# A change to a kernel

A Trainium2 kernel in raw Bass. Each change is traced through the code before it is run; then its result is given, and at the end why.

## The inputs

From the reference program:

~~~python
kernel_name = 'mk_flamingo_gated_d1_seqx_r4_4e4fe0'
~~~

The reference program's inputs, by name, type and shape:

~~~text
x: float32 [2, 1024, 256]
ctx_768: float32 [2, 64, 192]
g_xattn: float32 [1]
g_ffn: float32 [1]
L0_xattn_g_x: float32 [256]
L0_xattn_b_x: float32 [256]
L0_xattn_g_c: float32 [192]
L0_xattn_b_c: float32 [192]
L0_xattn_Wq: float32 [256, 1024]
L0_xattn_Wk: float32 [192, 1024]
L0_xattn_Wv: float32 [192, 1024]
L0_xattn_Wo: float32 [1024, 256]
L0_ffn_router_w: float32 [256, 8]
L0_ffn_router_b: float32 [8]
L0_ffn_w1: float32 [8, 256, 512]
L0_ffn_b1: float32 [8, 512]
L0_ffn_w2: float32 [8, 512, 256]
L0_ffn_b2: float32 [8, 256]
L0_ffn_sw1: float32 [2, 256, 512]
L0_ffn_sb1: float32 [2, 512]
L0_ffn_sw2: float32 [2, 512, 256]
L0_ffn_sb2: float32 [2, 256]
~~~

## The kernel

This version passes the check below. Parts that the changes do not touch are left out, as marked.

~~~python
import numpy as np
import concourse.bass as bass
from concourse import mybir
from contextlib import ExitStack
F32 = mybir.dt.float32
F32R = mybir.dt.float32r
I32 = mybir.dt.int32
U32 = mybir.dt.uint32
ALU = mybir.AluOpType
ACT = mybir.ActivationFunctionType
AX = mybir.AxisListType
P = 128
BATCH, SEQ, D = 2, 1024, 256
TOK = BATCH * SEQ
NT = TOK // P
TPB = SEQ // P
KD = D // P
H, DH, CTX, CDIM = 16, 64, 64, 192
# ... lines 19 to 21 left out
E, S, HID = 8, 2, 512
HC = HID // P
SHC = S * HC
# ... lines 25 to 30 stand in the diff
EARLY = 6
PAIRS = SHC // 2
# ... lines 33 to 37 left out
GROUPS = ((0, 4), (4, 8), (8, NT))
# ... lines 39 to 42 left out
NAME_TILES = (E - 1) * NT + SLOT_TILES
NAME = 3
IN_FLIGHT = 4
# ... lines 46 to 48 left out
def build(nc, x, ctx, g_xattn, g_ffn, g_x, b_x, g_c, b_c, Wq, Wk, Wv, Wo,
          router_w, router_b, w1, b1, w2, b2, sw1, sb1, sw2, sb2, out):
    st = ExitStack()
    with st:
        def sb(name, shape, dt=F32):
            return st.enter_context(nc.sbuf_tensor(name, shape, dt))
        def sem(name):
            return st.enter_context(nc.semaphore(name))
# ... lines 57 to 62 stand in the diff
        AT_X = 0
        AT_COLS = AT_X + NT * D
        AT_Y = AT_COLS + 2 * KD * SUB
        AT_YT = AT_Y + 2 * KC * INNER
        AT_W = AT_YT + KD * TOK
        AT_SW = AT_W + 2 * W_WORDS
        AT_STEP = AT_SW + 4 * SW_WORDS
# ... lines 70 to 76 left out
        def at_words(name, shape, word, dt=F32):
            return nc.alloc_sbuf_tensor_at(name, shape, dt, offset=origin + 4 * word)
# ... lines 79 to 85 left out
        A = split("A", [P, BATCH, KD, HJ], AT_W, AT_W + A_WORDS)
        VW = split("VW", [P, BATCH, NPAIR, D], AT_W + 2 * A_WORDS, AT_W + 3 * A_WORDS)
        w1_raw = at_words("w1_raw", [P, E, KD, HID], AT_W)
        w1_s = split("w1", [P, E, KD, HID], AT_W + W_WORDS, AT_W)
        w2_raw = at_words("w2_raw", [P, E, HC, D], AT_W2)
# ... lines 91 to 96 stand in the diff
        wv_sb = at_words("wv_sb", [P, KC, INNER], AT_Y + KC * INNER)
        wq_sb = at_words("wq_sb", [P, KD, INNER], AT_YT)
        wo_sb = at_words("wo_sb", [P, NPAIR, D], AT_YT + KD * INNER)
        b2_split = at_words("b2_split", [COPIES * GAP, D], AT_Y, F32R)
        def row_of(word, specs):
            got = []
            for name, shape, dt in specs:
                got.append(at_words(name, shape, word, dt))
                word += int(np.prod(shape[1:]))
                word = -(-word // 8) * 8
            return got, word
        (ctx_sb, cn, cnT, kbd, wqT), end = row_of(AT_W + 2 * A_WORDS, [
            ("ctx_sb", [P, CDIM], F32), ("cn", [P, CDIM], F32), ("cnT", [P, KC, P], F32),
            ("kbd", [P, NPAIR, BATCH, P], F32), ("wqT", [P, NPAIR, KD, P], F32)])
        assert end <= AT_W + 4 * A_WORDS
        (Eb0, Eb1, half_sum, zbuf, xn_raw, xn_hi, xn_lo, pt_hi, pt_lo, ybuf, yTb, vbd), scratch = row_of(AT_STEP, [
# ... lines 113 to 115 left out
            ("ybuf", [P, 2, D], F32), ("yTb", [P, 2, KD, P], F32), ("vbd", [P, NPAIR, BATCH, P], F32)])
        Eb = (Eb0, Eb1)
        NVEC, NCVEC = SHC + 2 * KD + E * HC, 2 * KC
# ... lines 119 to 125 stand in the diff
             ("before", [P, P], F32),
             ("iota_e_i", [P, E], I32), ("iota_tile_i", [P, NT], I32), ("iota_slot_i", [P, SLOT_TILES], I32),
             ("iota_e", [P, E], F32), ("iota_tile", [P, NT], F32), ("iota_slot", [P, SLOT_TILES], F32),
# ... lines 129 to 138 stand in the diff
             ("mv1", [P, NT, 2], F32), ("ve1", [P, NT], F32), ("ra", [P, NT], F32), ("rq", [P, NT], F32),
             ("rb", [P, NT], F32), ("r1", [P, NT], F32), ("mx", [P, 2, H], F32), ("sm", [P, 2, H], F32),
             ("rinv", [P, 2, H], F32), ("lg", [P, 2, E], F32), ("v8", [P, 2, 8], F32), ("i8", [P, 2, 8], U32)])
        assert AT_W2 <= scratch and end <= END, (scratch, end, END)
        run_t, run_e = ((run_a0, run_a1), (run_b0, run_b1)), (run_e0, run_e1)
# ... lines 144 to 148 left out
        early = shared_buffers("early", AT_COLS, AT_STEP)
        SUB_WORDS = 2 * KD * SUB + 4 * SUB + 2 * HT_WORDS
        late = shared_buffers("late", AT_W + W_WORDS, AT_W + W_WORDS + 2 * KD * SUB)
        final = shared_buffers("final", AT_W + W_WORDS + SUB_WORDS, AT_W2)
# ... lines 153 to 162 stand in the diff
        ident = sb("ident", [P, P])
        vec_col, cvec_col = sb("vec_col", [P, NVEC]), sb("cvec_col", [CK, NCVEC])
# ... lines 165 to 167 left out
        b1_col = vec_col[:, NVEC - E * HC:]
        b1_cur = sb("b1_cur", [P, 2, HC])
# ... lines 170 to 180 left out
        emap = sb("emap", [P, SLOT_TILES], I32)
# ... lines 182 to 195 left out
        consts, consts_a, counters, zeros_ready, names_filled, rows_zeroed, b2_hi, b2_ready = (
# ... lines 197 to 219 left out
        sw_hi_ready, sw_ready, w1_hi_ready, w1_ready, w2_hi_ready, w2_ready = (
            sem(n) for n in ("sw_hi_ready", "sw_ready", "w1_hi_ready", "w1_ready", "w2_hi_ready", "w2_ready"))
        tables_ready, rank_read, runs_ready = sem("tables_ready"), sem("rank_read"), sem("runs_ready")
        route, chosen_ready, count_psum, dif_ready, ex_ready, pos_ready, routed_all = (
            sem(n) for n in ("route", "chosen_ready", "count_psum", "dif_ready", "ex_ready", "pos_ready", "routed_all"))
        first_pair_used = sem("first_pair_used")
        cols_hi, cols_ready, comb_hi, comb_ready, comb_turned, cur_ready, sh_psum, sh_raw, sh_hi, sh_lo, acc_psum, acc_free = (
            sem(n) for n in ("cols_hi", "cols_ready", "comb_hi", "comb_ready", "comb_turned", "cur_ready", "sh_psum", "sh_raw",
                             "sh_hi", "sh_lo", "acc_psum", "acc_free"))
        names_ready, weights_kept, scattered = sem("names_ready"), sem("weights_kept"), sem("scattered")
        pair_summed, summed = sem("pair_summed"), sem("summed")
# ... lines 231 to 236 stand in the diff
        y_stored = [sem(f"y_stored{i}") for i in range(2)]
        bias_psum = sem("bias_psum")
        out_ready, out_stored = sem("out_ready"), sem("out_stored")
# ... lines 240 to 245 left out
        def at(t):
            return bass.ds(t, 1)
        def peeled(t):
            return isinstance(t, int)
# ... lines 250 to 262 left out
        def attention(eng, step, before={}):
# ... lines 264 to 274 left out
        SW_PIECES = LOOP1 - LOOP0
# ... lines 276 to 285 left out
        HALVES = (range(0, PAIRS // 2), range(PAIRS // 2, PAIRS))
# ... lines 287 to 311 stand in the diff
        GROUPS_OUT = (3, 0, 1, 2)
        assert EARLY * TPS == 3 * GROUP_OUT
        def group(g):
            return slice(g * GROUP_OUT, (g + 1) * GROUP_OUT)
        def tiles_before(s, par):
            return (s // 2) * 16 if peeled(s) else (s - par) * 8
        @block.sync
        def _(sp):
# ... lines 320 to 342 left out
            sp.wait_ge(zeros_ready, 3)
# ... lines 344 to 350 stand in the diff
                        sp.dma_start(bias_rows[first:first + BIAS_ROWS, :].bitcast(F32),
# ... lines 352 to 359 left out
            sp.wait_ge(s_psum, NT)
# ... lines 361 to 380 stand in the diff
            for g in GROUPS_OUT:
                for i in range(TOPK):
# ... lines 383 to 395 left out
        def _(pool):
# ... lines 397 to 400 left out
            nc.gpsimd.affine_select(out=ident[:, :], in_=ones[:, :], compare_op=ALU.is_equal, fill=0.0, base=0,
                                    pattern=[[-1, P]], channel_multiplier=1).then_inc(consts, 1)
            nc.gpsimd.affine_select(out=before[:, :], in_=ones[:, :], compare_op=ALU.is_gt, fill=0.0, base=0,
                                    pattern=[[1, P]], channel_multiplier=-1).then_inc(consts, 1)
            nc.gpsimd.memset(kbd[:, :, :, :], 0.0).then_inc(kv_zeroed, 1)
            pool.wait_ge(cmv_ready, 1)
            nc.gpsimd.tensor_scalar(vec[:, :], mvc[:, 1:2], EPS, None, ALU.add).then_inc(cve_ready, 1)
            pool.wait_ge(cve_ready, 1)
# ... lines 409 to 415 stand in the diff
                nc.gpsimd.iota(named[:, k, :, 1:2].bitcast(I32), [[P, NT], [1, 1]], base=k * TOK, channel_multiplier=1
                               ).then_inc(names_ready, 1)
            nc.gpsimd.memset(comb_s[:, :, :, :].bitcast(F32), 0.0).then_inc(counters, 1)
            nc.gpsimd.memset(bias_rows[:, :].bitcast(F32), 0.0).then_inc(counters, 1)
            nc.gpsimd.memset(no_names[:, :, 0:1], 0.0).then_inc(zeros_ready, 1)
            nc.gpsimd.memset(no_names[:, :, 2:3], 0.0).then_inc(zeros_ready, 1)
            nc.gpsimd.iota(no_names[:, :, 1:2].bitcast(I32), [[1, NAME_TILES], [1, 1]], base=TOPK * TOK,
                           channel_multiplier=NAME_TILES).then_inc(zeros_ready, 1)
            def twice_first(n_group):
                first, end = GROUPS[n_group]
# ... lines 426 to 432 left out
            def twice_last(n_group):
                first, end = GROUPS[n_group]
# ... lines 435 to 450 left out
            def step(i, par, has, fixed, turn=False):
# ... lines 452 to 520 left out
            def gather(s):
                pool.wait_ge(table_loaded[s % IN_FLIGHT], 16 * (s // IN_FLIGHT + 1))
# ... lines 523 to 533 stand in the diff
                                             ysl[:, s % 2, :], None).then_inc(y_stored[s % 2], 16)
            for kept in y_kept:
# ... lines 536 to 546 stand in the diff
        def _(act):
            for n, v in enumerate((g_c, b_c)):
# ... lines 549 to 560 left out
            for k in range(KC):
                nc.scalar.activation(cnT[0:CK, k, :], bank[0][0:CK, k * P:(k + 1) * P], ACT.Identity,
                                     bias=bc_col[:, k:k + 1], scale=gc_col[:, k:k + 1]).then_inc(cnt_ready, 1)
            def blocks(dst, n, src, scale):
# ... lines 565 to 567 left out
                for a in range(2):
                    rows = slice(a * DH, (a + 1) * DH)
# ... lines 570 to 603 left out
            def step(i, par, has, fixed, turn=False):
# ... lines 605 to 626 left out
                if has(i + 3):
# ... lines 628 to 630 left out
                    for k in range(KD):
                        last = nc.scalar.activation(xn_raw[:, q, k, :], bank[0][:, k * P:(k + 1) * P], ACT.Identity,
                                                    bias=bx_col[:, k:k + 1], scale=gx_col[:, k:k + 1])
# ... lines 634 to 670 left out
            def activations(j, buffers):
                _, stage, _ = buffers
                for u in range(2):
                    last = nc.scalar.activation(stage[:, j % 2, u, :], bank[2 + j][:, u * SUB:(u + 1) * SUB], ACT.Gelu,
                                                bias=sb1_col[:, 2 * j + u:2 * j + u + 1])
# ... lines 676 to 724 left out
            def turned(s, par):
                act.wait_ge(xt_psum, s + 1)
                nc.scalar.activation(xsT_hi[:, :, :], bank[par][:, 0:D].rearrange("p (k n) -> p k n", k=KD), ACT.Copy
                                     ).then_inc(xt_hi, 1)
            def output(s, par):
                act.wait_ge(ye_psum, s + 1)
                if not peeled(s) or s >= 2:
# ... lines 732 to 748 stand in the diff
                                                bias=b1_cur[:, par, m:m + 1])
# ... lines 750 to 759 stand in the diff
            shared(EARLY, late)
            shared(LAST, final)
        @block.tensor
        def _(pe):
# ... lines 764 to 838 left out
            def step(i, par, has, fixed, turn=False):
# ... lines 840 to 914 left out
                def output(parts, start, stop):
                    b = i // TPB
                    n = 0
                    for p_part, v_part in parts:
                        for c in range(NPAIR):
                            last = nc.tensor.matmul(bank[1][:, 0:D], p_part[:, c, :],
                                                    v_part[:, at(b), c, :].rearrange("p b n -> p (b n)"),
                                                    start=start and n == 0, stop=stop and n == NPAIR - 1)
                            n += 1
                    return last
# ... lines 925 to 987 left out
            def project(c, buffers, with_bias=True, with_later=False, acc=ACC, bias=None, ahead=None):
                products, hT_h, hT_l, add_bias = projection(buffers, acc)
                turn, slot = bias or (c, 0)
# ... lines 991 to 1030 left out
            products, hT_h, hT_l, _ = projection(early, ACC)
# ... lines 1032 to 1048 left out
            shared_step(SPLIT, early)
# ... lines 1050 to 1057 stand in the diff
                last.then_inc(xt_psum, 1)
            def give(s, par, u):
                pe.wait_ge(ht_lo, s + 1)
                if not peeled(s) or s >= 2:
                    pe.wait_ge(ye_ready, s - 1)
                n, e = 0, expert(u)
                for h_part, w_part in ((hr_hi, w2_s[0]), (hr_hi, w2_s[1]), (hr_lo, w2_s[0])):
                    for m in range(HC):
                        last = nc.tensor.matmul(bank[6 + par][:, 0:D], h_part[:, par, m, :],
                                                w_part[:, at(e), m, :].rearrange("p e n -> p (e n)"),
# ... lines 1068 to 1073 stand in the diff
                pe.wait_ge(sh_hi, last_early * PAIRS + (j + 1))
                return products(j, hT_h, sw2_s, start=(j == 0))
# ... lines 1076 to 1089 left out
            def left_of_last_early(s):
                if s == 0:
                    last_hi(3)
# ... lines 1093 to 1103 stand in the diff
                                                w_part[:, at(e), k, :].rearrange("p e n -> p (e n)"),
# ... lines 1105 to 1133 stand in the diff
            hidden(LAST, final)
            pe.wait_ge(ye_ready, SLOT_TILES)
# ... lines 1136 to 1139 left out
        def _(dve):
# ... lines 1141 to 1148 left out
                                    ).then_inc(cn_ready, 1)
            TABLES = 11
# ... lines 1151 to 1157 stand in the diff
                nc.vector.tensor_copy(iota_e[:, :], iota_e_i[:, :]).then_inc(tables_ready, 1)
                nc.vector.tensor_copy(iota_tile[:, :], iota_tile_i[:, :]).then_inc(tables_ready, 1)
                nc.vector.tensor_copy(iota_slot[:, :], iota_slot_i[:, :]).then_inc(tables_ready, 1)
                dve.wait_ge(tables_ready, TABLES - 1)
                nc.vector.tensor_scalar(first_row[:, :], iota_e[:, :], float(TOK), None, ALU.mult).then_inc(tables_ready, 1)
# ... lines 1163 to 1178 left out
            def fold_rest(half):
                for n in FOLD_HALVES[half]:
# ... lines 1181 to 1183 left out
                    part = [a[:, :, k, c * P:(c + 2) * P].rearrange("p b (c n) -> p c b n", c=2) for a in A]
# ... lines 1185 to 1207 left out
            def step(i, par, has, fixed, turn=False):
                q = 1 - par
                scores = psum[:, (2 + 2 * par) * BANK:(4 + 2 * par) * BANK].rearrange("p (h j) -> p h j", h=H)
                def rows():
# ... lines 1212 to 1300 left out
            def link(ins):
                count[0] += 1
                ins.then_inc(route, 1)
                dve.wait_ge(route, count[0])
# ... lines 1305 to 1309 left out
            def hidden_rest(c, j, buffers):
                _, stage, (hT_h, hT_l) = buffers
                dve.wait_ge(sh_hi, c * PAIRS + (j + 1))
                pair = slice(2 * j, 2 * j + 2)
                nc.vector.tensor_tensor(hT_l[:, pair, :], stage[:, j % 2, :, :], hT_h[:, pair, :].bitcast(F32),
                                        ALU.subtract).then_inc(sh_lo, 1)
# ... lines 1316 to 1417 left out
            upto = run_t[1][1][:, PADT:, :]
# ... lines 1419 to 1431 stand in the diff
                                             prob[:, k, :].unsqueeze(2).broadcast_to([P, NT, E]), ALU.mult))
            link(nc.vector.tensor_tensor(place[:, :, :], ohp[:, 0, :, :], ohp[:, 1, :, :], ALU.add))
            link(nc.vector.memset(comb[:, :, :], 1.0))
# ... lines 1435 to 1450 stand in the diff
                add_shared(1, t, acc_free)
            def w2_rest(e):
                dve.wait_ge(w2_hi_ready, W2_SPLIT.index(e) + 1)
                nc.vector.tensor_tensor(w2_s[1][:, e, :, :], w2_raw[:, e, :, :], w2_s[0][:, e, :, :].bitcast(F32),
                                        ALU.subtract).then_inc(w2_ready, 1)
# ... lines 1456 to 1482 left out
            def turned(s, par):
                dve.wait_ge(xt_hi, s + 1)
                nc.vector.tensor_tensor(xsT_lo[:, :, :], bank[par][:, 0:D].rearrange("p (k n) -> p k n", k=KD),
                                        xsT_hi[:, :, :].bitcast(F32), ALU.subtract).then_inc(xt_lo, 1)
            def hidden_left(s, par):
# ... lines 1488 to 1506 stand in the diff
            expert, fetch = experts(dve)
            fetch(0, 0)
# ... lines 1509 to 1515 stand in the diff
                dve.wait_ge(got[g], 16 * TOPK)
                nc.vector.tensor_tensor(y_got[0][:, group(g), :], y_got[0][:, group(g), :], y_got[1][:, group(g), :],
                                        ALU.add).then_inc(pair_summed, 1)
                dve.wait_ge(pair_summed, n + 1)
                nc.vector.tensor_tensor(xs_all[:, group(g), :], xs_all[:, group(g), :], y_got[0][:, group(g), :],
                                        ALU.add).then_inc(summed, 1)
# ... lines 1522 to 1553 left out
~~~

## The check

Each version is built for the chip and then run in the instruction-level simulator with its race detector on. The run must end, and the outputs must be finite and agree with the reference within bounds. A version can fail by a data race, a semaphore race, a deadlock, NaN or inf, wrong values, a read of memory that it has not written, or a refusal by the build. The simulator fills memory that was never written with NaN and refuses most reads of bytes that still belong to an earlier tile.

## Change 1, to the kernel above

~~~diff
--- before.py
+++ after.py
@@ -25,6 +25,10 @@
 TOPK = 2
 SLOT_TILES = TOK * TOPK // P + E - 1
 SLOTS = SLOT_TILES * P
+DOUBLES = (TOK * TOPK // P - E) // 2
+SINGLES = SLOT_TILES - 2 * DOUBLES
+DOUBLE0 = 6
+SINGLE1 = DOUBLE0 + 2 * DOUBLES
 SUB = 256
 TPS = SUB // P
 NSUB = TOK // SUB
@@ -57,6 +61,7 @@
         psum = st.enter_context(nc.psum_tensor("psum", [P, 8 * BANK], F32))
         bank = [psum[:, i * BANK:(i + 1) * BANK] for i in range(8)]
         y_rows = nc.dram_tensor("y_rows", [TOK, D], F32, kind="Internal").ap()
+        sw_lo_kept = nc.dram_tensor("sw_lo_kept", [P, 2 * S * KD * HID], F32, kind="Internal").ap()
         names = nc.dram_tensor("names", [NAME_TILES * P, NAME], F32, kind="Internal").ap()
         y_tok = nc.dram_tensor("y_tok", [TOPK * TOK + NAME_TILES * P, D], F32, kind="Internal").ap()
         HT_WORDS, W_WORDS, SW_WORDS = SHC * SUB, E * HC * D, S * KD * HID
@@ -91,6 +96,7 @@
         w2_s = split("w2", [P, E, HC, D], AT_W2_HI, AT_W2)
         sw_raw = at_words("sw_raw", [P, 2 * SW_WORDS], AT_SW + 2 * SW_WORDS)
         sw_s = split("sw", [P, 2 * SW_WORDS], AT_SW, AT_SW + 2 * SW_WORDS)
+        w1_cur = at_words("w1_cur", [P, 2, 2, KD, HID], AT_SW + 2 * SW_WORDS, F32R)
         sw1_s = [v[:, 0:SW_WORDS].rearrange("p (s k n) -> p s k n", s=S, k=KD) for v in sw_s]
         sw2_s = [v[:, SW_WORDS:].rearrange("p (m n) -> p m n", m=SHC) for v in sw_s]
         wk_sb = at_words("wk_sb", [P, KC, INNER], AT_Y)
@@ -119,7 +125,7 @@
         PADT, PADE = RANK_TILES // 2, E // 2
         (vec_rows, cvec_rows, b2_rows, st1, ones, before, iota_e_i, iota_tile_i, iota_slot_i,
          iota_e, iota_tile, iota_slot, oh, chosen, run_a0, run_a1, run_b0, run_b1, run_e0, run_e1, full_tile, tiles_e,  tot, place, picked, pos_f, passed,
-         emap_f, first_row, unused, moved, moved_f, val, idx, prob, dif, ex, den, mv1, ve1, ra, rq, rb, r1, mx, sm, rinv, lg, v8, i8), end = row_of(scratch, [
+         emap_f, first_row, unused, two_u, ends_s, moved, moved_f, val, idx, prob, dif, ex, den, mv1, ve1, ra, rq, rb, r1, mx, sm, rinv, lg, v8, i8), end = row_of(scratch, [
              ("vec_rows", [NVEC, P], F32), ("cvec_rows", [NCVEC, CK], F32),
              ("b2_rows", [COPIES * GAP, D], F32),
              ("st1", [P, NT, 6], F32), ("ones", [P, P], F32),
@@ -129,10 +135,10 @@
              ("oh", [P, TOPK, NT, E], F32), ("chosen", [P, NT, E], F32),
              ("run_a0", [P, PADT + RANK_TILES, E], F32), ("run_a1", [P, PADT + RANK_TILES, E], F32),
              ("run_b0", [P, PADT + RANK_TILES, E], F32), ("run_b1", [P, PADT + RANK_TILES, E], F32),
-             ("run_e0", [P, PADE + E], F32), ("run_e1", [P, PADE + E], F32),
+             ("run_e0", [P, 2, PADE + E], F32), ("run_e1", [P, 2, PADE + E], F32),
              ("full_tile", [P, E, NT], F32), ("tiles_e", [P, E], F32),
              ("tot", [P, NT, E], F32), ("place", [P, NT, E], F32), ("picked", [P, TOPK, NT, E], F32),
-             ("pos_f", [P, TOPK, NT], F32), ("passed", [P, SLOT_TILES, E - 1], F32), ("emap_f", [P, SLOT_TILES], F32), ("first_row", [P, E], F32), ("unused", [P, E], F32),
+             ("pos_f", [P, TOPK, NT], F32), ("passed", [P, SLOT_TILES, E - 1], F32), ("emap_f", [P, SLOT_TILES], F32), ("first_row", [P, E], F32), ("unused", [P, 2, E], F32), ("two_u", [P, E], F32), ("ends_s", [P, E], F32),
              ("moved", [P, SLOT_TILES, E - 1], F32), ("moved_f", [P, SLOT_TILES], F32),
              ("val", [P, NT, TOPK], F32), ("idx", [P, NT, TOPK], F32), ("prob", [P, TOPK, NT], F32),
              ("dif", [P, NT], F32), ("ex", [P, NT], F32), ("den", [P, NT], F32),
@@ -153,10 +159,18 @@
         y_got = [at_words(f"y_got{i}", [P, NT, D], AT_W + i * NT * D) for i in range(2)]
         assert 2 * NT * D <= W_WORDS and SUB_WORDS + 2 * KD * SUB <= W_WORDS
         assert 4 * SUB + 2 * HT_WORDS <= W_WORDS
-        (hs, hr, xsl, xsT_hi, xsT_lo, ysl, hr_hi, hr_lo), end = row_of(AT_STEP, [
+        (hs, hr, xsl, xsT_hi, xsT_lo, ysl, hr_hi, hr_lo, xsT2_lo), end = row_of(AT_STEP, [
             ("hs", [P, HID], F32), ("hr", [P, HC, P], F32), ("xsl", [P, 2, D], F32),
             ("xsT_hi", [P, KD, P], F32R), ("xsT_lo", [P, KD, P], F32R), ("ysl", [P, 2, D], F32),
-            ("hr_hi", [P, 2, HC, P], F32R), ("hr_lo", [P, 2, HC, P], F32R)])
+            ("hr_hi", [P, 2, HC, P], F32R), ("hr_lo", [P, 2, HC, P], F32R), ("xsT2_lo", [P, KD, 2 * P], F32R)])
+        AT_HS, AT_HR = AT_STEP, AT_STEP + HID
+        AT_XST = AT_HR + HC * P + 2 * D
+        AT_HR_HI = AT_XST + 2 * KD * P + 2 * D
+        xsl2 = at_words("xsl2", [P, 2, D], AT_HS)
+        hr2 = at_words("hr2", [P, 2, 2 * P], AT_HR)
+        xsT2_hi = at_words("xsT2_hi", [P, KD, 2 * P], AT_XST, F32R)
+        hr2_hi = at_words("hr2_hi", [P, HC, 2 * P], AT_HR_HI, F32R)
+        hr2_lo = at_words("hr2_lo", [P, HC, 2 * P], AT_HR_HI + 2 * HC * P, F32R)
         PAIR_WORDS = 2 * SUB
         assert 2 * D == PAIR_WORDS and 2 * KD * P == PAIR_WORDS and HID + HC * P == 4 * SUB
         assert end <= AT_W2
@@ -231,6 +245,9 @@
         table_loaded = [sem(f"table_loaded{i}") for i in range(IN_FLIGHT)]
         got = [sem(f"got{i}") for i in range(NT // GROUP_OUT)]
         xsl_loaded = [sem(f"xsl_loaded{i}") for i in range(2)]
+        xsl2_loaded = [sem(f"xsl2_loaded{i}") for i in range(2)]
+        half_used, sw_kept, sw_back = (sem(n) for n in ("half_used", "sw_kept", "sw_back"))
+        w1_moved = [sem(f"w1_moved{i}") for i in range(2)]
         xt_psum, xt_hi, xt_lo, b1_ready, h_psum, h_ready, ht_psum, ht_raw, ht_hi, ht_lo, ye_psum, ye_ready = (
             sem(n) for n in ("xt_psum", "xt_hi", "xt_lo", "b1_ready", "h_psum", "h_ready", "ht_psum", "ht_raw", "ht_hi",
                              "ht_lo", "ye_psum", "ye_ready"))
@@ -287,25 +304,31 @@
         FIRST_PARTS = (range(0, 1), range(1, 4), range(4, 5), range(5, 7), range(7, 2 * PAIRS))
         def turn_of(c):
             return c - len(LATER)
-        ROUTED0 = 5
-        ROUTED1 = SLOT_TILES - 2
-        UNROLL = 8
-        assert (ROUTED1 - ROUTED0) % UNROLL == 0 and UNROLL % IN_FLIGHT == 0
+        assert DOUBLE0 % 2 == 0 and DOUBLES % 2 == 0 and 2 < DOUBLE0 < SINGLES
+        def entry(s):
+            return s if s < DOUBLE0 else s + SINGLES - DOUBLE0 if s < SINGLE1 else s - 2 * DOUBLES
+        def tile_of(d):
+            return 2 * d + DOUBLE0
+        def wide(d):
+            return 2 <= d < DOUBLES and d % 2 == 0
+        HS_TURNS = DOUBLE0
         def experts(eng):
             regs = [eng.alloc_register(f"expert{n}") for n in range(IN_FLIGHT)]
-            def fetch(s, u):
-                eng.load(regs[u % IN_FLIGHT], emap[0:1, at(s)])
-            return (lambda u: eng.snap(regs[u % IN_FLIGHT], min_val=0, max_val=E - 1)), fetch
-        def routed(eng, step, before={}):
-            for s in range(ROUTED0):
+            def fetch(n, q):
+                eng.load(regs[n % IN_FLIGHT], emap[0:1, at(q)])
+            return (lambda n: eng.snap(regs[n % IN_FLIGHT], min_val=0, max_val=E - 1)), fetch
+        def routed(eng, step, double, before={}):
+            for s in range(DOUBLE0):
                 if s in before:
                     before[s]()
-                step(s, s % 2, s)
-            with eng.Fori(0, (ROUTED1 - ROUTED0) // UNROLL) as j:
-                for u in range(UNROLL):
-                    step(j * UNROLL + (u + ROUTED0), (u + ROUTED0) % 2, u + ROUTED0)
-            for s in range(ROUTED1, SLOT_TILES):
-                step(s, s % 2, s)
+                step(s, s % 2)
+            double(0, 0, tile_of(0), 0)
+            with eng.Fori(0, DOUBLES // 2 - 1) as j:
+                for u in range(2):
+                    double(None, 1 - u, j * 4 + tile_of(1 + u), j)
+            double(DOUBLES - 1, 1, tile_of(DOUBLES - 1), DOUBLES // 2 - 1)
+            for s in range(SINGLE1, SLOT_TILES):
+                step(s, s % 2)
         LAST = NSUB - 1
         assert LAST == EARLY + 1
         ACC, LAST_ACC = 6, 2
@@ -344,7 +367,7 @@
             sp.dma_start(names.rearrange("(p j) c -> p j c", p=P), no_names[:, :, :]).then_inc(names_filled, 16)
             def move_rows():
                 sp.wait_ge(b2_ready, 1)
-                sp.wait_ge(counters, 5)
+                sp.wait_ge(counters, 6)
                 for b in range(BLOCKS):
                     for n in range(COPIES):
                         first = b * GAP + n * BIAS_ROWS
@@ -361,20 +384,43 @@
             sp.dma_start(w1_raw[:, :, :, :], w1.rearrange("e (k p) n -> p e k n", p=P)).then_inc(ld_w1, 16)
             for t in range(NT - 4, NT):
                 keep_y(t)
+            sp.wait_ge(sw_ready, SW_PIECES)
+            sp.dma_start(sw_lo_kept[:, :], sw_s[1][:, :].bitcast(F32)).then_inc(sw_kept, 16)
             sp.wait_ge(routed_all, 1)
             sp.wait_ge(pos_ready, TOPK * len(RANKED))
             sp.wait_ge(names_filled, 16)
             sp.dma_start(w2_raw[:, :, :, :], w2.rearrange("e (m p) n -> p e m n", p=P)).then_inc(ld_w2, 16)
+            double_expert = sp.alloc_register("double_expert")
+            def move_weights(d):
+                sp.load(double_expert, emap[0:1, entry(tile_of(d)):entry(tile_of(d)) + 1])
+                e = sp.snap(double_expert, min_val=0, max_val=E - 1)
+                for n in range(2):
+                    sp.dma_start(w1_cur[:, d % 2, n, :, :].bitcast(F32),
+                                 w1_s[n][:, at(e), :, :].rearrange("p a k n -> p (a k) n").bitcast(F32)
+                                 ).then_inc(w1_moved[d % 2], 16)
             sp.wait_ge(scattered, 16 * TOPK * NT)
             regs = [sp.alloc_register(f"names{n}") for n in range(IN_FLIGHT)]
             for s in range(SLOT_TILES):
                 n = s % IN_FLIGHT
                 if s >= IN_FLIGHT:
                     sp.wait_ge(xt_psum, s - IN_FLIGHT + 1)
-                sp.load(regs[n], name_tile[0:1, s:s + 1])
+                sp.load(regs[n], name_tile[0:1, entry(s):entry(s) + 1])
                 row = sp.snap(regs[n], min_val=0, max_val=NAME_TILES - 1)
                 sp.dma_start(table[:, s, :], name_tiles[at(row)].rearrange("a p c -> p (a c)")
                              ).then_inc(table_loaded[n], 16)
+                if s == DOUBLE0 - 1:
+                    sp.wait_ge(ht_psum, 1)
+                    sp.wait_ge(sw_kept, 16)
+                    sp.wait_ge(w1_ready, E)
+                    move_weights(0)
+                    move_weights(1)
+                d = (s - DOUBLE0) // 2
+                if 2 <= d < DOUBLES and s % 2 == 1:
+                    sp.wait_ge(h_psum, tile_of(d - 1))
+                    move_weights(d)
+                if s == SINGLE1 + 1:
+                    sp.wait_ge(h_psum, SINGLE1)
+                    sp.dma_start(sw_s[1][:, :].bitcast(F32), sw_lo_kept[:, :]).then_inc(sw_back, 16)
             sp.wait_ge(ye_psum, SLOT_TILES)
             sp.wait_ge(y_stored[0], 16 * ((SLOT_TILES + 1) // 2))
             sp.wait_ge(y_stored[1], 16 * (SLOT_TILES // 2))
@@ -409,7 +455,8 @@
             nc.gpsimd.tensor_tensor(rc[:, :], vec[:, :], minus_half[:, 0:1], ALU.pow).then_inc(crc_ready, 1)
             nc.gpsimd.iota(iota_e_i[:, :], [[1, E]], base=0, channel_multiplier=0).then_inc(counters, 1)
             nc.gpsimd.iota(iota_tile_i[:, :], [[P, NT]], base=0, channel_multiplier=0).then_inc(counters, 1)
-            nc.gpsimd.iota(iota_slot_i[:, :], [[1, SLOT_TILES]], base=0, channel_multiplier=0).then_inc(counters, 1)
+            nc.gpsimd.iota(iota_slot_i[:, 0:SINGLES], [[1, SINGLES]], base=0, channel_multiplier=0).then_inc(counters, 1)
+            nc.gpsimd.iota(iota_slot_i[:, SINGLES:], [[1, 2 * DOUBLES]], base=0, channel_multiplier=0).then_inc(counters, 1)
             for k in range(TOPK):
                 nc.gpsimd.iota(named[:, k, :, 0:1].bitcast(I32), [[P, NT], [1, 1]], base=0, channel_multiplier=1
                                ).then_inc(names_ready, 1)
@@ -523,11 +570,20 @@
                 if s == 0:
                     pool.wait_ge(sh_lo, (EARLY - 1) * PAIRS + 1)
                     pool.wait_ge(first_pair_used, 1)
-                if s >= 2:
+                d = (s - DOUBLE0) // 2
+                if wide(d):
+                    if d == 2:
+                        pool.wait_ge(ht_psum, HS_TURNS)
+                    else:
+                        pool.wait_ge(xt_psum, s - 3)
+                elif 3 <= d < DOUBLES:
+                    pool.wait_ge(xt_psum, s - 3)
+                elif s >= 2:
                     pool.wait_ge(xt_psum, s - 1)
-                nc.gpsimd.indirect_dma_start(xsl[:, s % 2, :], None, y_rows,
+                into, loaded = (xsl2, xsl2_loaded) if wide(d) else (xsl, xsl_loaded)
+                nc.gpsimd.indirect_dma_start(into[:, s % 2, :], None, y_rows,
                                              bass.IndirectOffsetOnAxis(ap=table[:, s, 0:1].bitcast(I32), axis=0)
-                                             ).then_inc(xsl_loaded[s % 2], 16)
+                                             ).then_inc(loaded[s % 2], 16)
             def scatter(s):
                 pool.wait_ge(ye_ready, s + 1)
                 nc.gpsimd.indirect_dma_start(y_tok, bass.IndirectOffsetOnAxis(ap=table[:, s, 1:2].bitcast(I32), axis=0),
@@ -536,11 +592,34 @@
                 pool.wait_ge(kept, 16 * NT // 2)
             gather(0)
             gather(1)
-            for s in range(SLOT_TILES):
+            for s in range(DOUBLE0):
+                gather(s + 2)
+                if s >= 3:
+                    scatter(s - 3)
+            gather(DOUBLE0 + 2)
+            gather(DOUBLE0 + 3)
+            scatter(DOUBLE0 - 3)
+            for n in range(2):
+                gather(tile_of(2) + n)
+            scatter(DOUBLE0 - 2)
+            for n in range(2):
+                gather(tile_of(3) + n)
+            scatter(DOUBLE0 - 1)
+            for d in range(1, DOUBLES):
+                if d + 3 < DOUBLES:
+                    for n in range(2):
+                        gather(tile_of(d + 3) + n)
+                if d == DOUBLES - 2:
+                    for n in range(2):
+                        gather(SINGLE1 + n)
+                if d == DOUBLES - 1:
+                    gather(SINGLE1 + 2)
+                for n in range(2):
+                    scatter(tile_of(d - 1) + n)
+            for s in range(SINGLE1 + 1, SLOT_TILES):
                 if s + 2 < SLOT_TILES:
                     gather(s + 2)
-                if s >= 3:
-                    scatter(s - 3)
+                scatter(s - 3)
             for s in range(SLOT_TILES - 3, SLOT_TILES):
                 scatter(s)
         @block.scalar
@@ -732,17 +811,26 @@
                     act.wait_ge(y_stored[par], tiles_before(s, par))
                 nc.scalar.activation(ysl[:, par, :], bank[6 + par][:, 0:D], ACT.Identity,
                                      scale=table[:, at(s), 2:3].rearrange("p a c -> p (a c)")).then_inc(ye_ready, 1)
-            def step(s, par, u):
-                if not peeled(s) or s + 1 < SLOT_TILES:
+            def turned_wide(s, par):
+                act.wait_ge(xt_psum, s + 2)
+                nc.scalar.activation(xsT2_hi[:, :, :], bank[par][:, 0:2 * D].rearrange("p (k n) -> p k n", k=KD), ACT.Copy
+                                     ).then_inc(xt_hi, 2)
+            def step(s, par):
+                if s + 1 == DOUBLE0:
+                    turned_wide(s + 1, 0)
+                elif s + 1 < SLOT_TILES:
                     turned(s + 1, 1 - par)
                 else:
                     act.wait_ge(h_psum, SLOT_TILES)
                     columns(EARLY, late)
-                if not peeled(s) or s >= 2:
+                if s == SINGLE1:
+                    output(s - 2, 0)
+                    output(s - 1, 1)
+                elif s >= 2 and s != SINGLE1 + 1:
                     output(s - 2, par)
-                act.wait_ge(ht_psum, s + 1)
+                act.wait_ge(ht_psum, s + 1 if s < DOUBLE0 else s + 1 - 2 * DOUBLES)
                 act.wait_ge(b1_ready, s + 1)
-                if not peeled(s) or s >= 1:
+                if s >= 1:
                     act.wait_ge(ht_lo, s)
                 for m in range(HC):
                     last = nc.scalar.activation(hr[:, m, :], bank[4 + par][:, m * P:(m + 1) * P], ACT.Gelu,
@@ -750,10 +838,36 @@
                 last.then_inc(ht_raw, 1)
                 act.wait_ge(ht_raw, s + 1)
                 nc.scalar.activation(hr_hi[:, par, :, :], hr[:, :, :], ACT.Copy).then_inc(ht_hi, 1)
+            def double(d, par, s, j):
+                def gelus(h):
+                    act.wait_ge(h_psum, s + (h + 1))
+                    act.wait_ge(ht_lo, s + h)
+                    for m in range(2):
+                        last = nc.scalar.activation(hr2[:, m, :], bank[2 + 2 * par + h][:, m * 2 * P:(m + 1) * 2 * P], ACT.Gelu,
+                                                    bias=b1_cur[:, par, 2 * h + m:2 * h + m + 1])
+                    last.then_inc(ht_raw, 1)
+                def kept(h):
+                    act.wait_ge(ht_raw, s + (h + 1))
+                    if d == 0:
+                        act.wait_ge(ye_psum, DOUBLE0 - 1 + h)
+                    else:
+                        act.wait_ge(half_used, s + (h - 1 - DOUBLE0))
+                    nc.scalar.activation(hr2_hi[:, 2 * h:2 * h + 2, :], hr2[:, :, :], ACT.Copy).then_inc(ht_hi, 1)
+                act.wait_ge(b1_ready, s + 2)
+                gelus(0)
+                if d == DOUBLES - 1:
+                    turned(SINGLE1, 0)
+                else:
+                    turned_wide(s + 2, 1 - par)
+                kept(0)
+                gelus(1)
+                kept(1)
+                output(s - 2, 0)
+                output(s - 1, 1)
             act.wait_ge(sh_lo, (EARLY - 1) * PAIRS + 2)
             turned(0, 0)
             w2_copy(0)
-            routed(act, step)
+            routed(act, step, double)
             output(SLOT_TILES - 2, SLOT_TILES % 2)
             columns(LAST, final)
             output(SLOT_TILES - 1, (SLOT_TILES - 1) % 2)
@@ -1050,8 +1164,8 @@
             with pe.Fori(DELAY, DELAY + len(LATER)) as c:
                 shared_step(c, early, with_later=True)
             def turn(s, par):
-                pe.wait_ge(xsl_loaded[par], tiles_before(s, par) + 16)
-                if not peeled(s) or s >= 2:
+                pe.wait_ge(xsl_loaded[par], 16 * (s // 2 + 1) if s < DOUBLE0 else 16 * (s // 2 + 1) - 16 * (DOUBLES // 2 - 1))
+                if s >= 2:
                     pe.wait_ge(xt_lo, s - 1)
                 for k in range(KD):
                     last = nc.tensor.transpose(bank[par][:, k * P:(k + 1) * P], xsl[:, par, k * P:(k + 1) * P], ident[:, :])
@@ -1068,6 +1182,31 @@
                                                 start=(n == 0), stop=(n == 3 * HC - 1))
                         n += 1
                 last.then_inc(ye_psum, 1)
+            def turn_wide(rows, loaded, times, s, par):
+                for n in range(2):
+                    pe.wait_ge(loaded[n], times)
+                    if n == 0:
+                        pe.wait_ge(xt_lo, s - 2)
+                    for k in range(KD):
+                        last = nc.tensor.transpose(bank[par][:, k * 2 * P + n * P:k * 2 * P + (n + 1) * P],
+                                                   rows[:, n, k * P:(k + 1) * P], ident[:, :])
+                    last.then_inc(xt_psum, 1)
+            def give_wide(s, n):
+                e = expert(n)
+                pe.wait_ge(ye_ready, s)
+                for h in range(2):
+                    pe.wait_ge(ht_lo, s + (h + 1))
+                    for t in range(2):
+                        for i, (h_part, w_part) in enumerate(((hr2_hi, w2_s[0]), (hr2_hi, w2_s[1]), (hr2_lo, w2_s[0]))):
+                            for m in (2 * h, 2 * h + 1):
+                                last = nc.tensor.matmul(bank[6 + t][:, 0:D], h_part[:, m, t * P:(t + 1) * P],
+                                                        w_part[:, at(e), m, :].rearrange("p e n -> p (e n)"),
+                                                        start=(h == 0 and i == 0 and m == 0),
+                                                        stop=(h == 1 and i == 2 and m == HC - 1))
+                        if h == 1:
+                            last.then_inc(ye_psum, 1)
+                    if h == 0:
+                        last.then_inc(half_used, 1)
             last_early = EARLY - 1
             products, hT_h, hT_l, add_bias = projection(early, ACC)
             def last_hi(j):
@@ -1093,11 +1232,16 @@
                 if s == 1:
                     last_lo(2)
                     last_lo(3)
-            def step(s, par, u):
+            def step(s, par):
                 pe.wait_ge(xt_lo, s + 1)
-                if not peeled(s) or s >= 2:
-                    pe.wait_ge(h_ready, s - 1)
-                n, e = 0, expert(u)
+                if s < DOUBLE0:
+                    if s >= 2:
+                        pe.wait_ge(h_ready, s - 1)
+                elif s < SINGLE1 + 2:
+                    pe.wait_ge(ht_raw, s - 3)
+                else:
+                    pe.wait_ge(h_ready, s - 1 - 2 * DOUBLES)
+                n, e = 0, expert(s)
                 for x_part, w_part in ((xsT_hi, w1_s[0]), (xsT_hi, w1_s[1]), (xsT_lo, w1_s[0])):
                     for k in range(KD):
                         last = nc.tensor.matmul(bank[2 + par][:, :], x_part[:, k, :],
@@ -1105,29 +1249,69 @@
                                                 start=(n == 0), stop=(n == 3 * KD - 1))
                         n += 1
                 last.then_inc(h_psum, 1)
-                if not peeled(s) or s + 1 < SLOT_TILES:
-                    fetch(s + 1, u + 1)
-                    turn(s + 1, 1 - par)
-                if not peeled(s) or s >= 2:
-                    if peeled(s) and s == 2:
+                if s + 1 < SLOT_TILES:
+                    fetch(s + 1, entry(s + 1))
+                    if s + 1 == DOUBLE0:
+                        turn_wide(xsl, xsl_loaded, 16 * (DOUBLE0 // 2 + 1), s + 1, 0)
+                    else:
+                        turn(s + 1, 1 - par)
+                if s == SINGLE1:
+                    give_wide(s - 2, 1)
+                elif s >= 2 and s != SINGLE1 + 1:
+                    if s == 2:
                         pe.wait_ge(w2_ready, E)
                         pe.wait_ge(acc_free, EARLY * TPS + 2)
-                    give(s - 2, par, u - 2)
-                if peeled(s) and s < 2:
+                    give(s - 2, par, s - 2)
+                if s < 2:
                     left_of_last_early(s)
-                pe.wait_ge(h_ready, s + 1)
-                if not peeled(s) or s >= 2:
+                pe.wait_ge(h_ready, s + 1 if s < DOUBLE0 else s + 1 - 2 * DOUBLES)
+                if s >= 2:
                     pe.wait_ge(ht_raw, s - 1)
                 for m in range(HC):
                     last = nc.tensor.transpose(bank[4 + par][:, m * P:(m + 1) * P], hs[:, m * P:(m + 1) * P], ident[:, :])
                 last.then_inc(ht_psum, 1)
+            def double(d, par, s, j):
+                pe.wait_ge(xt_lo, s + 2)
+                if d == 0:
+                    pe.wait_ge(h_ready, DOUBLE0)
+                else:
+                    pe.wait_ge(ht_raw, s - 2)
+                pe.wait_ge(w1_moved[par], 32 * (j + 1 + (1 - par)) if d != 0 else 32)
+                for m in range(HC):
+                    n, half = 0, m // 2
+                    for x_part, w_part in ((xsT2_hi, 0), (xsT2_hi, 1), (xsT2_lo, 0)):
+                        for k in range(KD):
+                            last = nc.tensor.matmul(bank[2 + 2 * par + half][:, (m % 2) * 2 * P:(m % 2 + 1) * 2 * P],
+                                                    w1_cur[:, par, w_part, k, m * P:(m + 1) * P],
+                                                    x_part[:, k, :], start=(n == 0), stop=(n == 3 * KD - 1))
+                            n += 1
+                    if m % 2 == 1:
+                        last.then_inc(h_psum, 1)
+                if d == 0:
+                    give(DOUBLE0 - 2, 0, DOUBLE0 - 2)
+                    fetch(0, entry(tile_of(0)))
+                    turn_wide(xsl, xsl_loaded, 16 * (DOUBLE0 // 2 + 2), s + 2, 1)
+                    give(DOUBLE0 - 1, 1, DOUBLE0 - 1)
+                elif d == DOUBLES - 1:
+                    fetch(SINGLE1, entry(SINGLE1))
+                    fetch(1, entry(s))
+                    turn(SINGLE1, 0)
+                    give_wide(s - 2, 0)
+                else:
+                    fetch(par, s + (SINGLES - DOUBLE0))
+                    if par == 1:
+                        turn_wide(xsl2, xsl2_loaded, j * 16 + 16, s + 2, 0)
+                    else:
+                        turn_wide(xsl, xsl_loaded, j * 16 + 16 * (DOUBLE0 // 2 + 3), s + 2, 1)
+                    give_wide(s - 2, 1 - par)
             expert, fetch = experts(pe)
             fetch(0, 0)
             last_early_sub()
             pe.wait_ge(w1_ready, E)
             pe.wait_ge(sh_raw, EARLY * PAIRS)
-            routed(pe, step)
+            routed(pe, step, double)
             give(SLOT_TILES - 2, SLOT_TILES % 2, SLOT_TILES - 2)
+            pe.wait_ge(sw_back, 16)
             hidden(EARLY, late, range(0, 1))
             give(SLOT_TILES - 1, (SLOT_TILES - 1) % 2, SLOT_TILES - 1)
             hidden(EARLY, late, range(1, PAIRS))
@@ -1151,7 +1335,7 @@
             def rank_tables():
                 for r in (*run_t[0], *run_t[1], *run_e):
                     nc.vector.memset(r[:, :, :] if len(r.shape) == 3 else r[:, :], 0.0).then_inc(tables_ready, 1)
-                dve.wait_ge(counters, 5)
+                dve.wait_ge(counters, 6)
                 dve.wait_ge(consts, 1)
                 nc.vector.tensor_reduce(block_of[:, :], ident[:, :].rearrange("p (b n) -> p b n", b=BLOCKS), AX.X, ALU.add
                                         ).then_inc(tables_ready, 1)
@@ -1419,13 +1603,6 @@
             link(nc.vector.tensor_tensor(full_tile[:, :, :], upto[:, RANK_TILES - 1, :].unsqueeze(2).broadcast_to([P, E, NT]),
                                          iota_tile[:, :].unsqueeze(1).broadcast_to([P, E, NT]), ALU.is_gt))
             link(nc.vector.tensor_reduce(tiles_e[:, :], full_tile[:, :, :], AX.X, ALU.add))
-            link(nc.vector.tensor_copy(run_e[0][:, PADE:], tiles_e[:, :]))
-            f, d = 0, 1
-            while d < E:
-                link(nc.vector.tensor_tensor(run_e[1 - f][:, PADE:], run_e[f][:, PADE:], run_e[f][:, PADE - d:PADE + E - d],
-                                             ALU.add))
-                f, d = 1 - f, 2 * d
-            ends = run_e[f][:, PADE:]
             hidden_rest(1, 1, early)
             for k in range(TOPK):
                 link(nc.vector.tensor_tensor(ohp[:, k, :, :], oh[:, k, :, :],
@@ -1435,16 +1612,36 @@
             link(nc.vector.tensor_scalar(comb[:, :, 0:E], place[:, :, :], float(S), None, ALU.mult))
             hidden_rest(1, 2, early)
             columns_rest(2, early)
-            link(nc.vector.tensor_tensor(passed[:, :, :], iota_slot[:, :].unsqueeze(2).broadcast_to([P, SLOT_TILES, E - 1]),
-                                         ends[:, 0:E - 1].unsqueeze(1).broadcast_to([P, SLOT_TILES, E - 1]), ALU.is_ge))
+            hidden_rest(1, 3, early)
+            link(nc.vector.tensor_copy(run_e[0][:, 0, PADE:], tiles_e[:, :]))
+            link(nc.vector.tensor_reduce(run_e[0][:, 1, PADE:], full_tile[:, :, 1::2], AX.X, ALU.add))
+            f, d = 0, 1
+            while d < E:
+                link(nc.vector.tensor_tensor(run_e[1 - f][:, :, PADE:], run_e[f][:, :, PADE:],
+                                             run_e[f][:, :, PADE - d:PADE + E - d], ALU.add))
+                f, d = 1 - f, 2 * d
+            ends, pairs = run_e[f][:, 0, PADE:], run_e[f][:, 1, PADE:]
+            in_pairs = run_e[1 - f][:, 1, :]
+            link(nc.vector.tensor_scalar(in_pairs[:, PADE:], pairs, float(DOUBLES), 2.0, ALU.min, ALU.mult))
+            link(nc.vector.tensor_tensor(ends_s[:, :], ends, in_pairs[:, PADE:], ALU.subtract))
+            link(nc.vector.tensor_tensor(two_u[:, :], in_pairs[:, PADE:], in_pairs[:, PADE - 1:PADE + E - 1], ALU.subtract))
+            link(nc.vector.tensor_scalar(unused[:, 1, :], two_u[:, :], -1.0, float(NT), ALU.mult, ALU.add))
+            link(nc.vector.tensor_scalar(unused[:, 0, :], tiles_e[:, :], -1.0, float(NT), ALU.mult, ALU.add))
+            link(nc.vector.tensor_tensor(unused[:, 0, 0:E - 1], unused[:, 0, 0:E - 1], two_u[:, 1:E], ALU.add))
+            parts = ((slice(0, SINGLES), ends_s[:, 0:E - 1]), (slice(SINGLES, SLOT_TILES), in_pairs[:, PADE:PADE + E - 1]))
+            for part, stops in parts:
+                size = part.stop - part.start
+                link(nc.vector.tensor_tensor(passed[:, part, :], iota_slot[:, part].unsqueeze(2).broadcast_to([P, size, E - 1]),
+                                             stops.unsqueeze(1).broadcast_to([P, size, E - 1]), ALU.is_ge))
             link(nc.vector.tensor_reduce(emap_f[:, :], passed[:, :, :], AX.X, ALU.add))
             link(nc.vector.tensor_copy(emap[:, :], emap_f[:, :]))
-            hidden_rest(1, 3, early)
-            link(nc.vector.tensor_scalar(unused[:, :], tiles_e[:, :], -1.0, float(NT), ALU.mult, ALU.add))
-            link(nc.vector.tensor_tensor(moved[:, :, :], passed[:, :, :],
-                                         unused[:, 0:E - 1].unsqueeze(1).broadcast_to([P, SLOT_TILES, E - 1]), ALU.mult))
+            for n, (part, _) in enumerate(parts):
+                size = part.stop - part.start
+                link(nc.vector.tensor_tensor(moved[:, part, :], passed[:, part, :],
+                                             unused[:, n, 0:E - 1].unsqueeze(1).broadcast_to([P, size, E - 1]), ALU.mult))
             link(nc.vector.tensor_reduce(moved_f[:, :], moved[:, :, :], AX.X, ALU.add))
             link(nc.vector.tensor_tensor(moved_f[:, :], moved_f[:, :], iota_slot[:, :], ALU.add))
+            link(nc.vector.tensor_scalar(moved_f[:, 0:SINGLES], moved_f[:, 0:SINGLES], two_u[:, 0:1], None, ALU.add))
             nc.vector.tensor_copy(name_tile[:, :], moved_f[:, :]).then_inc(routed_all, 1)
             dve.wait_ge(routed_all, 1)
             for t in range(TPS):
@@ -1488,19 +1685,45 @@
                 dve.wait_ge(ht_hi, s + 1)
                 nc.vector.tensor_tensor(hr_lo[:, par, :, :], hr[:, :, :], hr_hi[:, par, :, :].bitcast(F32), ALU.subtract
                                         ).then_inc(ht_lo, 1)
-            def step(s, par, u):
-                if not peeled(s) or s >= 2:
+            def turned_wide(s, par):
+                dve.wait_ge(xt_hi, s + 2)
+                nc.vector.tensor_tensor(xsT2_lo[:, :, :], bank[par][:, 0:2 * D].rearrange("p (k n) -> p k n", k=KD),
+                                        xsT2_hi[:, :, :].bitcast(F32), ALU.subtract).then_inc(xt_lo, 2)
+            def bias_of(n, par):
+                return nc.vector.tensor_copy(b1_cur[:, par, :], b1_col[:, bass.ds(expert(n) * HC, HC)])
+            def step(s, par):
+                if s >= 2:
                     dve.wait_ge(ht_raw, s - 1)
-                nc.vector.tensor_copy(b1_cur[:, par, :], b1_col[:, bass.ds(expert(u) * HC, HC)]).then_inc(b1_ready, 1)
+                bias_of(s, par).then_inc(b1_ready, 1)
                 dve.wait_ge(h_psum, s + 1)
                 nc.vector.tensor_copy(hs[:, :], bank[2 + par][:, :]).then_inc(h_ready, 1)
-                if not peeled(s) or s + 1 < SLOT_TILES:
-                    fetch(s + 1, u + 1)
-                    turned(s + 1, 1 - par)
-                if not peeled(s) or s >= 1:
+                if s + 1 < SLOT_TILES:
+                    fetch(s + 1, entry(s + 1))
+                    if s + 1 == DOUBLE0:
+                        turned_wide(s + 1, 0)
+                    else:
+                        turned(s + 1, 1 - par)
+                if s >= 1 and s != SINGLE1:
                     hidden_left(s - 1, 1 - par)
-                if peeled(s) and s + 1 == SLOT_TILES:
+                if s + 1 == SLOT_TILES:
                     columns_rest(EARLY, late)
+            def double(d, par, s, j):
+                def half_left(h):
+                    dve.wait_ge(ht_hi, s + (h + 1))
+                    nc.vector.tensor_tensor(hr2_lo[:, 2 * h:2 * h + 2, :], hr2[:, :, :], hr2_hi[:, 2 * h:2 * h + 2, :].bitcast(F32),
+                                            ALU.subtract).then_inc(ht_lo, 1)
+                if d == 0:
+                    hidden_left(DOUBLE0 - 1, 1)
+                dve.wait_ge(ht_raw, s - (1 if d == 0 else 2))
+                bias_of(2 + par, par).then_inc(b1_ready, 2)
+                if d == DOUBLES - 1:
+                    fetch(SINGLE1, entry(SINGLE1))
+                    turned(SINGLE1, 0)
+                else:
+                    fetch(2 + (1 - par), s + (2 + SINGLES - DOUBLE0))
+                    turned_wide(s + 2, 1 - par)
+                half_left(0)
+                half_left(1)
             def late_start():
                 add_step(EARLY - 1)
                 bias_weights(EARLY, LAST)
@@ -1509,7 +1732,7 @@
             turned(0, 0)
             w2_rest(6)
             w2_rest(7)
-            routed(dve, step, {1: lambda: w2_rest(0), 2: late_start})
+            routed(dve, step, double, {1: lambda: w2_rest(0), 2: late_start})
             hidden_left(SLOT_TILES - 1, (SLOT_TILES - 1) % 2)
             def add_got(n):
                 g = GROUPS_OUT[n]
~~~

### Trace

1. The diff, hunk by hunk.
   - Constants: with TOK=2048 and E=8, SLOT_TILES=39, DOUBLES=12, SINGLES=15, DOUBLE0=6, SINGLE1=30.
   - DRAM `sw_lo_kept`; SBUF `w1_cur` over `sw_s[1]`.
   - Rank tables: `run_e0/1` become 3-D, `unused` doubles, `two_u` and `ends_s` are new.
   - Step buffers: `xsT2_lo` is new; `xsl2`, `hr2`, `xsT2_hi`, `hr2_hi`, `hr2_lo` are overlays.
   - Semaphores: `xsl2_loaded`, `half_used`, `sw_kept`, `sw_back`, `w1_moved`.
   - `routed`: six singles, twelve doubles (ten in a Fori), nine singles.
   - SP: `counters` 6, weight moves, `entry`, save and restore of the low shared weights.
   - Pool: a split iota, new gather waits, a new gather/scatter order.
   - ACT, PE, DVE: `turned_wide`, `double`, `turn_wide`, `give_wide`, changed waits in `step`; DVE also makes the new slot tables.

2. Overlays, in words from AT_STEP: hs 0–512, hr 512–1024, xsl 1024–1536, xsT_hi and xsT_lo 1536–2048, ysl 2048–2560, hr_hi 2560–3584, hr_lo 3584–4608, xsT2_lo 4608–5120. AT_XST = 512+512+512 = 1536 and AT_HR_HI = 1536+512+512 = 2560 agree. Early's hT_l runs from 3072 to 5120, so xsT2_lo lies on its pair 3, which `last_lo(3)` reads in PE step 1. The first xsT2_lo write follows `xt_hi` 8, which follows `xt_psum` 8 from PE step 5. The Trainium skill's TensorE page says matmuls finish in program order, so this closes.

3. Is `w1_cur` written while the low shared weights are still read? `move_weights(0)` waits `ht_psum` 1, `sw_kept` 16 and `w1_ready` 8. `ht_psum` 1 comes after `last_hi(3)` in PE step 0. The body of `last_lo` is left out, so its use of low weights cannot be settled. Restore waits `h_psum` 30, the last half of d=11, and PE waits `sw_back` before `hidden(EARLY, late, ...)`.

4. Slot tables: `full_tile[:, :, 1::2]` counts full pairs, `pairs` is capped at 12 and doubled, so pair ends are even and two adjacent entries share an expert. The `PADE` columns stay zero from the memset, whose 3-D branch now covers `run_e`. `counters` has one more increment, and both printed waits become 6. `entry(6)=15`, `entry(29)=38`, `entry(30)=6`, `entry(38)=14`. Closed.

5. Row loads. `xsl_loaded` counts by use: singles 0–5 give 3 per parity, d=0 the 4th, d=1 the 5th, d=3 the 6th, up to d=11 the 10th, tile 30 the 11th. The waits are 64, 80, `j*16+96` (96 at d=3, 160 at d=11), and 16·16−16·5 = 176 at s=30. `xsl2` waits `j*16+16`, 16 for d=2. The first gather into it waits `ht_psum` 6, the last read of `hs` before the doubles. Closed.

6. Hidden banks and `ht_raw`. d=0 uses banks 2 and 3 after `h_ready` 6; d=1 uses 4 and 5 after `ht_raw` 6; d=2 uses 2 and 3 after `ht_raw` 8, both d=0 halves. Single 30 waits `ht_raw` 27, the first half of d=10 in bank 2; single 31 waits 28, the second half in bank 3. No collision is found.

7. Expert registers. PE d=0 uses regs[0] for `give(4)` before `fetch(0, 15)`, and regs[1] for `give(5)`. d=1 fetches regs[1] from 17 and `give_wide(6, 0)` reads regs[0]. DVE step 5 fetches regs[2] from 15, which d=0's `bias_of(2)` reads; then regs[3] from 17. Weight waits: d=0 32, d=1 on par 1 32, d=2 on par 0 64, two DMAs each. Closed.

8. Does `half_used` count what ACT waits for? The only increment is in `give_wide`: `if h == 0:` then `last.then_inc(half_used, 1)`. At `h == 1` only `ye_psum` is incremented. That makes one increment per pair of tiles. ACT's `kept(h)` waits `half_used, s + (h - 1 - DOUBLE0)` for every d but 0. At d=1, s=8: h=0 needs 8−7 = 1, h=1 needs 2. At d=2, s=10: 3 and 4. So the waits ask for two per pair.

9. Trip d=0. ACT: `gelus(0)`, `turned_wide(8, 1)`, `kept(0)` on `ye_psum` 5, `gelus(1)` on `ht_lo` 7, `kept(1)` on `ye_psum` 6, then outputs 4 and 5. PE supplies `ye_psum` 5 and 6 through `give(4)` and `give(5)`; the latter needs `ht_lo` 6, from `hidden_left(5)` first in DVE's d=0, and `ye_ready` 4 from ACT step 5. This trip ends, with `ye_ready` 6 and `half_used` 0.

10. Trip d=1. PE computes h (`h_psum` 9, 10), turns tiles 10 and 11, and enters `give_wide(6, 0)`: `ye_ready` 6 holds, `ht_lo` 7 holds, `half_used` becomes 1; `ht_lo` 8 holds, `ye_psum` becomes 7 and 8. ACT passes `gelus(0)`, `turned_wide(10, 0)`, `kept(0)` with `half_used` 1, and `gelus(1)` once DVE has made `ht_lo` 9. `kept(1)` then waits `half_used` 2.

11. Can the second increment come anyway? It belongs to `give_wide(8, 1)` in PE's d=2. That call first executes `pe.wait_ge(ye_ready, s)` with s=8. `ye_ready` 7 and 8 come from `output(6, 0)` and `output(7, 1)`, which ACT issues after `kept(1)` in its d=1 body. ACT waits for PE and PE waits for ACT. Only `give_wide` names `half_used` as an increment, and the semaphore is new, so no omitted line can raise it. The stall holds on every schedule.

12. Remaining places. The other engines stop behind it: Pool's `scatter(6)` needs `ye_ready` 7, and DVE's `half_left(1)` of d=1 needs `ht_hi` 10. The singles from 30 on are not reached. Bias buffers before the stall: `b1_cur[1]` for d=1 waits `ht_raw` 6, after tile 5 read it. New operands are SBUF or PSUM on PE, ACT and DVE, and each double half fills 512 fp32 columns of one bank, so no illegal operand is found. `give_wide` keeps its two groups in banks 6 and 7, so neither start clears the other.

13. Weighing: the part about `last_lo` rests on left-out lines and is only a possible doubt. The count mismatch on `half_used` is certain and met in the first Fori trip: one increment per pair against waits that advance by two. The forecast is a hang, with ACT at `half_used` 2 and PE at `ye_ready` 8.

Verdict before the run: it deadlocks (chance of passing: 3 in 100).

### Result

The version deadlocked.

~~~text
DeadlockException: Deadlock detected!
simulate(): machine quiescent with 7 timeline(s) still parked — deadlock:
  Core 0: PE waits for ACT, ACT waits for PE.
  The program has branches, so an instruction said to be still to come may never run.
  Core 0: PE is stuck at I-5255 (RegisterAlu, just before kernel.py:1202): ye_ready (Sem249) is 6 and must be >= 8. ACT I-2400 (Activation, kernel.py:812) would add 1, but comes 4 instructions after I-2383, where ACT is stuck; 16 more instructions would add to it.
  Core 0: ACT is stuck at I-2383 (Activation, kernel.py:855): half_used (Sem233) is 1 and must be >= 2. PE I-5172 (Matmult, kernel.py:1202) adds 1 on each pass of its loop, and PE is stuck in that loop at I-5255; 3 more instructions would add to it.
  Core 0: SP is stuck at I-484 (TensorLoad, kernel.py:395): h_psum (Sem242) is 12 and must be >= 14. PE I-5106 (Matmult, kernel.py:1284) adds 1 on each pass of its loop, and PE is stuck in that loop at I-5255; 14 more instructions would add to it.
  Core 0: PL is stuck at I-1367 (RegisterMove, just before kernel.py:589): ye_ready (Sem249) is 6 and must be >= 7. ACT I-2400 (Activation, kernel.py:812) would add 1, but comes 4 instructions after I-2383, where ACT is stuck; 16 more instructions would add to it.
  Core 0: DVE is stuck at I-7659 (TensorTensor, kernel.py:1713): ht_hi (Sem246) is 9 and must be >= 10. ACT I-2374 (Activation, kernel.py:855) adds 1 on each pass of its loop, and ACT is stuck in that loop at I-2383; 14 more instructions would add to it.
~~~

## Trying a fix

Steps 8 to 11 found it: `give_wide` raises `half_used` once per pair, while `kept(1)` at d=1 needs 2, so ACT's 1 of 2 and PE's `ye_ready` 6 of 8 close the cycle. ACT needs d for half 0 and a finished-pair count for half 1, which `ye_psum` already gives.

~~~diff
--- before.py
+++ after.py
@@ -849,8 +849,8 @@
                 def kept(h):
                     act.wait_ge(ht_raw, s + (h + 1))
-                    if d == 0:
-                        act.wait_ge(ye_psum, DOUBLE0 - 1 + h)
+                    if d == 0 or h == 1:
+                        act.wait_ge(ye_psum, s + (h - 1))
                     else:
-                        act.wait_ge(half_used, s + (h - 1 - DOUBLE0))
+                        act.wait_ge(half_used, j * 2 + (2 - par))
                     nc.scalar.activation(hr2_hi[:, 2 * h:2 * h + 2, :], hr2[:, :, :], ACT.Copy).then_inc(ht_hi, 1)
                 act.wait_ge(b1_ready, s + 2)
~~~

Half 0 now waits `half_used` 1 at d=1, 2 at d=2 and 11 at d=11, one per `give_wide`. Half 1 waits `ye_psum` s, raised by both last matmuls of the previous pair, after every read of its second half; the outputs behind it need that count anyway. At d=0 the values stay 5 and 6. The later doubles, the singles from 30 and the restore of the low shared weights run for the first time, so a hidden fault is the main risk. Chance of passing: 77 in 100.

The patched version passed the check.

The run confirms that the doubles, the later singles and the restore complete; the patched version was not run on a chip. The patch cures the fault: each overwrite still follows its readers, no order beyond that need is added, and nothing of the change is given up. `ye_psum` is no "finished-pair count": it rises once per tile, so a finished pair adds two, which is why the wait is s. No other place to mend shows.

## Why change 1 failed

The rule comes from the code: a wait is met only if the increments that can come before it reach its target, so none that it needs may lie behind the waiter's own later work. Before the change, `output(s - 2, par)` waited for `ye_psum` ahead of each reuse of `hr_hi[par]`. A chip would hang as well (not run): the Trainium skill's page on debugging hangs names an unsatisfiable set of semaphore waits as a usual cause.

The trace in hindsight. The forecast of the trace was right. Steps 8 to 11 decided it and hold, and step 12's account of the engines that stop behind the cycle agrees with the message for Pool and DVE.

Step 2's place for early's hT_l rests on the left-out body of `shared_buffers`, and step 3 left `last_lo` open. The repair touches neither, and the pass of the patched version leaves no sign of a fault there in the simulator. The run showed no second fault.

To carry over. When a loop body is widened to handle two tiles, and a wait's target is computed from the tile index, check that the increments to that semaphore add up, per trip, to the amount by which the target grows, and that no increment the wait needs lies behind work the waiter issues later.
